# A change to a kernel

A Trainium2 kernel in raw Bass. Each change is traced through the code before it is run; then its result is given, and at the end why.

## The inputs

From the reference program:

~~~python
kernel_name = 'mk_adaln_attn_ffn_d2_seqx_r8_e5ee10'
~~~

The reference program's inputs, by name, type and shape:

~~~text
x: float32 [4, 256, 256]
fside_BxSxS_0: float32 [4, 256, 256]
cond_512: float32 [4, 64]
L0_cond_w: float32 [256]
L0_cond_u: float32 [256]
L0_attn_Wq: float32 [3072, 256]
L0_attn_Wk: float32 [3072, 256]
L0_attn_Wv: float32 [2048, 256]
L0_attn_Wo: float32 [256, 2048]
L0_cond2_w: float32 [256]
L0_cond2_u: float32 [256]
L0_ffn_w1: float32 [1024, 256]
L0_ffn_b1: float32 [1024]
L0_ffn_gamma: float32 [1024]
L0_ffn_beta: float32 [1024]
L0_ffn_w2: float32 [256, 1024]
L0_ffn_b2: float32 [256]
L1_cond_w: float32 [256]
L1_cond_u: float32 [256]
L1_attn_q_a_w: float32 [192, 256]
L1_attn_q_a_ln_w: float32 [192]
L1_attn_q_b_w: float32 [3072, 192]
L1_attn_kv_a_w: float32 [128, 256]
L1_attn_kv_a_ln_w: float32 [64]
L1_attn_kv_b_w: float32 [4096, 64]
L1_attn_o_w: float32 [256, 2048]
L1_attn_idx_wq_b_w: float32 [2048, 192]
L1_attn_idx_wk_w: float32 [128, 256]
L1_attn_idx_kn_w: float32 [128]
L1_attn_idx_kn_b: float32 [128]
L1_attn_idx_wproj_w: float32 [16, 256]
L1_cond2_w: float32 [256]
L1_cond2_u: float32 [256]
L1_ffn_W_up: float32 [1024, 256]
L1_ffn_W_gate: float32 [1024, 256]
L1_ffn_W_down: float32 [256, 1024]
~~~

## The kernel

This version passes the check below. Parts that the changes do not touch are left out, as marked.

~~~python
from contextlib import ExitStack
import numpy as np
import concourse.bass as bass
from concourse import mybir
F32 = mybir.dt.float32
F32R = mybir.dt.float32r
BF16 = mybir.dt.bfloat16
ACT = mybir.ActivationFunctionType
ALU = mybir.AluOpType
AX = mybir.AxisListType
P = 128
B, T, C = 4, 256, 256
N = B * T
NT = N // P
KC = C // P
# ... lines 16 to 22 left out
HALF = N // 2
MAGIC = 12582912.0
SWAP = [p ^ 16 for p in range(32)]
class Chain:
    def __init__(self, eng, sem):
        self.eng, self.sem, self.n, self.reg, self.k = eng, sem, 0, None, 0
    def did(self, ins):
        ins.then_inc(self.sem, 1)
        self.n += 1
        return ins
    def wait(self):
        self.eng.wait_ge(self.sem, self.n if self.reg is None else self.reg * self.k + self.n)
    def step(self, ins):
        self.did(ins)
# ... lines 37 to 40 left out
    def close(self, rounds):
        took = self.n + self.start * self.k - self.at
        assert took == self.k, f"the body takes {took} steps"
        self.n, self.reg = self.at + rounds * self.k, None
def pick(t, at, cols):
    if isinstance(at, int):
        return t[:, at, cols]
    return t[:, bass.ds(at, 1), cols].rearrange("p a n -> p (a n)")
def adaln_block(nc, a, out, stop=None, dbgo=None):
# ... lines 50 to 63 left out
    with ctx:
        keep = Arena(base0)
        gtok = keep("gtok", [P, 3 * KC, NT, P])
# ... lines 67 to 90 left out
        gbuf = [m(n, [P, HALF]) for n in ("nf", "nb", "df", "db", "euk", "dd")]
        nb, db = gbuf[1], gbuf[3]
# ... lines 93 to 102 left out
        ot = m("ot", [P, 2, N])
# ... lines 104 to 119 left out
        gbuf2 = [pre(n + "2", [P, HALF]) for n in ("nf", "nb", "df", "db", "euk", "dd")]
        assert pre.at <= at_end
        def gate_buffers(gu, prologue=False):
            return gbuf2 if prologue and gu % 2 else gbuf
# ... lines 124 to 211 left out
        ps = [ctx.enter_context(nc.psum_tensor(f"ps{i}", [P, 512], F32)) for i in range(8)]
        chunk_bank, score_bank, turn_bank, pv_bank = ps[0:2], ps[2:4], ps[4], ps[5:7]
# ... lines 214 to 228 left out
        s_euk, s_scan, s_dd, s_sums, s_gg, s_gused = (sem(n) for n in (
# ... lines 230 to 233 left out
        s_chunk, s_free = sem("chunk_ready"), [sem(f"chunk_bank{x}_free") for x in range(2)]
# ... lines 235 to 237 left out
        s_turn, s_pt, s_pv, s_o = (sem(n) for n in ("probs_turned", "pt_ready", "pv_ready", "o_ready"))
        s_x1 = sem("x1_added")
        s_rsum, s_rhi, s_ones = sem("rope_summed"), sem("rope_upper"), sem("ones_ready")
        s_gtok = sem("gtok_ready")
# ... lines 242 to 271 left out
        def barrier(eng, k):
            eng.drain().then_inc(phase, 1)
            eng.wait_ge(phase, 5 * k)
        LATENT = {2: (0,), 3: (1,), NT: (2, 3), NT + 1: (4, 5), NT + 2: (6, 7)}
        def skewed(eng, body, chain=None, k=0):
            for t in range(4):
                body(t, t % 2, lambda d, t=t: 0 <= t - d < NT)
            with eng.Fori(2, 4) as i:
                if chain:
                    chain.loop(i, 2, k)
                for x in range(2):
                    body(i * 2 + x, x, lambda d: True)
                if chain:
                    chain.close(2)
            for t in range(NT, NT + 3):
                body(t, t % 2, lambda d, t=t: 0 <= t - d < NT)
        def chunks(g, last):
# ... lines 289 to 302 stand in the diff
                for s in range(4):
                    for kind, w in front[s] + tail[s]:
                        places[h, kind, w] = n
                        n += 1
            return places, n
        PG, NG = numbered(True, False)
        P6, N6 = numbered(False, False)
        P7, N7 = numbered(False, True)
# ... lines 311 to 314 left out
        def chunk_at(i, h, kind, w):
            if not isinstance(i, int):
                return i * NG + (FIRST + PG[h, kind, w])
            if i < NGATED:
                return FIRST + i * NG + PG[h, kind, w]
            return FIRST + NGATED * NG + ((P6[h, kind, w]) if i == 6 else N6 + P7[h, kind, w])
        def bank_at(i, h, kind, w):
            return (PG if not isinstance(i, int) or i < NGATED else P6 if i == 6 else P7)[h, kind, w] % 2
        def uses_at(i, h, kind, w):
            if not isinstance(i, int):
                return i * (NG // 2) + (FIRST + PG[h, kind, w]) // 2
            return chunk_at(i, h, kind, w) // 2
        def pairs(eng, body, chain=None, k=0):
            with eng.Fori(0, NGATED) as i:
                if chain:
                    chain.loop(i, 0, k)
                body(i, True, False)
                if chain:
                    chain.close(NGATED)
            body(6, False, False)
            body(7, False, True)
        @block.sync
        def _(sp):
# ... lines 338 to 348 left out
            with sp.Fori(0, PAIRS - 1) as i:
                sp.wait_ge(s_whi, i * 2 + 1)
                sp.wait_ge(s_wlo, i * 2 + 1)
                sp.dma_start(wst[0][:, :, :], a["wqk0"][bass.ds(i * 2 + 2, 1), :, :, :].rearrange("a p k n -> (a p) k n")).then_inc(in_w[0], 16)
                sp.wait_ge(s_wvhi, i + 1)
                sp.wait_ge(s_wvlo, i + 1)
                sp.dma_start(wvst[:, :, :], a["wv0"][bass.ds(i + 1, 1), :, :, :].rearrange("a p k n -> (a p) k n")).then_inc(in_wv, 16)
                sp.wait_ge(s_whi, i * 2 + 2)
                sp.wait_ge(s_wlo, i * 2 + 2)
                sp.dma_start(wst[1][:, :, :], a["wqk0"][bass.ds(i * 2 + 3, 1), :, :, :].rearrange("a p k n -> (a p) k n")).then_inc(in_w[1], 16)
            sp.wait_ge(s_gused, 2 * NGATED + 1)
# ... lines 360 to 373 left out
            elif stop == 2:
# ... lines 375 to 399 left out
            with sp.Fori(0, PAIRS - 1) as i:
                for x in range(2):
                    sp.wait_ge(q_wlo, i * 2 + (x + 1))
                    sp.dma_start(wi[x][:, :, :], a["wi"][bass.ds(i * 2 + (2 + x), 1), :, :, :].rearrange("a p k n -> (a p) k n")).then_inc(in_q[x], 16)
            def attention_weights(i):
                for x in range(2):
                    sp.wait_ge(q_wlo, i * 2 + (H - 1 + x))
                    src = a["wq1"][i * 2 + x] if isinstance(i, int) else a["wq1"][bass.ds(i * 2 + x, 1), :, :, :].rearrange("a p k n -> (a p) k n")
                    sp.dma_start(wi[x][:, :, KVR:P], src).then_inc(in_q[x], 16)
# ... lines 409 to 422 left out
            with sp.Fori(0, 2) as n:
                for x in range(2):
                    sp.wait_ge(j_x, n * 2 + (x + 2))
                    sp.dma_start(out[:, bass.ds(n * 4 + 2 * x, 2), :], xo[x][:, :].rearrange("p (t c) -> p t c", t=2)).then_inc(j_out[x], 16)
# ... lines 427 to 429 left out
        def _(gp):
            ch = Chain(gp, pch)
            for t, val in ((ident, 0.0), (identb, 0.0), (half, -0.5)):
                ch.did(gp.memset(t[:, :], val))
            ch.did(gp.memset(clipc[:, 0:1], 1.0 - MAGIC))
            ch.did(gp.memset(clipc[:, 1:2], 2.0))
            ch.wait()
            for t in (ident, identb):
                gp.affine_select(out=t[:, :], in_=t[:, :], compare_op=ALU.not_equal, fill=1.0, base=0,
# ... lines 439 to 447 stand in the diff
                ch.did(gp.tensor_tensor(nf[:, :], nf[:, :], nb[:, :], ALU.add))
                gp.tensor_tensor(df[:, :], df[:, :], dd[:, :], ALU.add).then_inc(s_sums, 1)
            def split_w(x, hd):
                gp.wait_ge(s_whi, hd + 1)
                gp.tensor_tensor(wlo[x][:, :, :], wst[x][:, :, :], whi[x][:, :, :].bitcast(F32), ALU.subtract).then_inc(s_wlo, 1)
            def split_wv(i):
                gp.wait_ge(s_wvhi, i + 1)
# ... lines 455 to 460 left out
            for gu in range(2 * KC):
                bh, c = divmod(gu, KC)
                gate_sums(gu, kt[:, c, bh * HALF:(bh + 1) * HALF], True)
# ... lines 464 to 469 left out
            def body(i, g, last):
                if last:
                    gp.wait_ge(s_gused, 2 * NGATED + 1)
                    gp.memset(ones0[:, :], 1.0).then_inc(s_ones, 1)
                rope_sin(i * 4 + 2)
                if g:
                    gate_sums(i * 2 + 4, pick(kt, i % 2, slice(0, HALF)))
                if not last:
                    split_w(0, i * 2 + 2)
                    split_wv(i + 1)
                    rope_sin(i * 4 + 4)
                if g:
# ... lines 482 to 488 stand in the diff
            ch.step(gp.memset(wabs[QR - P:P, 1, :], 0.0))
            gp.wait_ge(in_e, 64)
            def steps(t, x, on):
                if on(1):
                    gp.wait_ge(e_ve, t)
                    gp.tensor_tensor(sm[1 - x][:, 9:10], sm[1 - x][:, 8:9], half[:, 0:1], ALU.pow).then_inc(e_rstd, 1)
                if on(2):
                    gp.tensor_tensor(xb[x][:, :], pick(xtok, t - 2, slice(0, C)), b2b[:, :], ALU.add).then_inc(e_xb, 1)
                if on(1):
                    gp.wait_ge(e_z, t)
                    ch.step(gp.tensor_tensor(hb[1 - x][:, :], hb[1 - x][:, :], gamb[:, :], ALU.mult))
                    gp.tensor_tensor(hb[1 - x][:, :], hb[1 - x][:, :], betb[:, :], ALU.add).then_inc(e_beta, 1)
# ... lines 501 to 519 left out
            ch.did(gp.memset(acc[:, :, :], 0.0))
            ch.did(gp.memset(causb[:, :, :], 0.0))
# ... lines 522 to 528 left out
            def rope_q(n, x, w, tab, first=False):
                gp.wait_ge(q_front, (n * 4) + (2 * w + 2))
                ch.step(gp.tensor_tensor(ish[w][:, :], ish[w][:, :], tab[:, :], ALU.mult))
                if not first:
                    gp.wait_ge(q_scores, (n * 4) - 3)
                gp.tensor_tensor(iq[x][:, w * HALF:(w + 1) * HALF], ish[w][:, :], it1[w][:, :], ALU.add).then_inc(q_ready, 1)
# ... lines 535 to 558 left out
            for k in range(3):
                gp.wait_ge(j_clip, 2 * k + 2)
                gp.tensor_scalar(wt[k][:, :], uround[:, :], -1.0, 1.0, ALU.mult, ALU.add).then_inc(j_tern, 1)
# ... lines 562 to 574 left out
        def _(act):
# ... lines 576 to 584 left out
            def gate_exp(gu, prologue=False):
                euk = gate_buffers(gu, prologue)[4]
                act.wait_ge(s_ukmin, gu + 1)
                act.activation(euk[:, :], euk[:, :], ACT.Exp).then_inc(s_euk, 1)
            def split_w(x, hd):
                act.wait_ge(in_w[x], (hd - x) * 8 + 16)
                act.wait_ge(s_wused, hd + 1)
                act.activation(whi[x][:, :, :], wst[x][:, :, :], ACT.Copy).then_inc(s_whi, 1)
            def split_wv(i):
                act.wait_ge(in_wv, i * 16 + 16)
                act.wait_ge(s_wvused, i + 1)
                act.activation(wvhi[:, :, :], wvst[:, :, :], ACT.Copy).then_inc(s_wvhi, 1)
            def copy_chunk(g, bank, dst, done, scale=1.0, src=None):
                act.wait_ge(s_chunk, g + 1)
                src = chunk_bank[bank][:, :] if src is None else src
                act.activation(dst, src, ACT.Copy, scale=scale).then_inc(done, 1)
                act.drain().then_inc(s_free[bank], 1)
            QS = DN ** -0.5
            def qkv_chunk(g, bank, x, kind, w):
                if kind == "q":
                    copy_chunk(g, bank, qn[x][:, w * HALF:(w + 1) * HALF], s_qk, QS)
                elif kind == "k":
                    copy_chunk(g, bank, kn[x][:, w * HALF:(w + 1) * HALF], s_qk)
                else:
                    copy_chunk(g, bank, v[:, 2 * w:2 * w + 2, :].rearrange("p a b -> p (a b)"), s_v)
            def rope_upper(rn, x, w):
                act.wait_ge(s_rsum, rn + w + 1)
                s = slice(w * HALF, (w + 1) * HALF)
                lo, hi = slice(0, DR), slice(DR, P)
                act.activation(qr[x][lo, s], rt1[w][lo, :], ACT.Copy)
                act.activation(kr[x][hi, s], rt1[w][hi, :], ACT.Copy)
                if x == 0:
                    act.activation(qr[x][hi, s], rt1[w][lo, :], ACT.Copy)
                else:
                    act.activation(kr[x][lo, s], rt1[w][hi, :], ACT.Copy)
                act.drain().then_inc(s_rhi, 1)
# ... lines 621 to 626 left out
            def upper_y(gu):
                bh, c = divmod(gu, KC)
                cols = slice(bh * HALF, (bh + 1) * HALF)
                act.wait_ge(s_y, gu + 1)
                act.activation(yhi[:, c, cols], y32[:, c, cols], ACT.Copy).then_inc(s_yhi, 1)
            def first_chunk(n):
                kind, w = FIRST_CHUNKS[n]
                if kind != "r":
                    qkv_chunk(n, n % 2, 0, kind, w)
            gate_exp(0, True)
# ... lines 637 to 640 left out
            gate_exp(1, True)
# ... lines 642 to 644 left out
            gate_exp(2, True)
            upper_y(1)
            gate_exp(3, True)
# ... lines 648 to 654 left out
            rope_upper(0, 0, 0)
            for n in range(5, FIRST):
                first_chunk(n)
                if n == 7:
                    rope_upper(0, 0, 1)
                    exps(0, 0)
            def gate_copy(gu, ci, bh):
                act.wait_ge(s_sums, gu)
                for src, r in ((ekv, nb), (ek, db)):
# ... lines 664 to 669 stand in the diff
                    act.wait_ge(s_abs, k)
                act.activation(wround[:, :], wtern[k][:, :], ACT.Abs, accum_out=wsum[:, k:k + 1]).then_inc(s_abs, 1)
            def ternary_round(k):
                act.wait_ge(s_wscale, k + 1)
                act.wait_ge(s_abs, 2)
                if k:
                    act.wait_ge(s_tern, k)
                act.activation(wround[:, :], wtern[k][:, :], ACT.Copy, bias=MAGIC, scale=wrec[:, k:k + 1]).then_inc(s_round, 1)
            def body(i, g, last):
                for h, (front, tail) in enumerate(chunks(g, last)):
                    for s in range(4):
                        if s == 2 and not g:
                            (ternary_round if last else ternary_abs)(h)
# ... lines 683 to 711 stand in the diff
                return
            def latent_copy(n):
                act.wait_ge(s_hw, n + 1)
                bank = ps[n % 2]
                if n < 4:
                    k, g8 = n % 2, n // 2
                    rows = P if k == 0 else QR - P
                    act.activation(wabs[0:rows, k, g8 * 512:(g8 + 1) * 512], bank[0:rows, :], ACT.Copy).then_inc(s_hwc, 1)
                else:
                    act.activation(wvo[:, 2 * (n - 4):2 * (n - 4) + 2, :].rearrange("p a b -> p (a b)"), bank[:, :], ACT.Copy).then_inc(s_hwc, 1)
            def steps(t, x, on):
                if isinstance(t, int) and t == NT:
                    act.wait_ge(in_f, 16 * 7)
                    act.activation(wfhi[:, :, :], wfst[:, :, :], ACT.Copy).then_inc(f_w, 1)
                if on(0):
                    act.wait_ge(e_scale, t + 1)
                    act.activation(y[x][:, :], y[x][:, :], ACT.Copy, bias=MAGIC, scale=sm[x][:, 2:3]).then_inc(e_qm, 1)
# ... lines 729 to 731 left out
                if on(0):
                    act.wait_ge(e_qt, t + 1)
                    act.activation(yqt[x][:, :, :].rearrange("p a b -> p (a b)"), qturn[x][:, 0:C], ACT.Copy).then_inc(e_qtc, 1)
# ... lines 735 to 738 left out
                if on(2):
                    act.wait_ge(e_scale2, t - 1)
                    act.activation(hb[x][:, :], hb[x][:, :], ACT.Copy, bias=MAGIC, scale=sm[x][:, 18:19]).then_inc(e_qm2, 1)
                if on(2):
                    act.wait_ge(e_qt2, t - 1)
                    act.activation(hqt[x][:, :, :].rearrange("p a b -> p (a b)"), turn2[:, :], ACT.Copy).then_inc(e_qtc2, 1)
# ... lines 745 to 752 left out
            def fsteps(t, x, on):
                o = 1 - x
                if on(0):
                    act.activation(fsg[x][:, :], pick(xtok, t, slice(0, C)), ACT.Sigmoid).then_inc(f_sig, 1)
# ... lines 757 to 760 left out
                if on(0):
                    act.wait_ge(f_yt, t + 1)
                    act.activation(fyhi[x][:, :, :].rearrange("p a b -> p (a b)"), fturn[x][:, 0:C], ACT.Copy).then_inc(f_hi, 1)
                if on(3):
                    act.wait_ge(f_t, t - 2)
                    cols = bass.ds((t - 3) * P, P)
                    act.activation(ikt[:, cols], fout[o][:, 3 * P:4 * P], ACT.Copy)
                    act.activation(qrhi[:, 0, cols], fout[o][:, 0:P], ACT.Copy, scale=lnw[:, 0:1])
                    act.activation(qrhi[0:QR - P, 1, cols], fout[o][0:QR - P, P:2 * P], ACT.Copy, scale=lnw[0:QR - P, 1:2])
                    act.drain().then_inc(f_hi2, 1)
                if on(1):
                    act.wait_ge(f_rstd, t)
                    act.activation(qrs[o][:, :], fp[o][:, 0:QR], ACT.Copy, scale=fs[o][:, 12:13]).then_inc(f_qrs, 1)
                    act.activation(pick(iw, t - 1, slice(0, H)), fp[o][:, 448:464], ACT.Copy, scale=H ** -0.5).then_inc(f_free, 1)
                    act.wait_ge(f_ki, t)
                    act.activation(pick(vl, t - 1, slice(0, KVR)), ki[o][:, 0:KVR], ACT.Copy).then_inc(f_vl, 1)
            skewed(act, fsteps)
            def split_q(n, x):
                act.wait_ge(in_q[x], (n - x) * 8 + 16)
                act.wait_ge(q_wused, n + 1)
                act.activation(wihi[x][:, :, :], wi[x][:, :, :], ACT.Copy).then_inc(q_whi, 1)
# ... lines 782 to 788 left out
            def stage_q(m, x):
                act.wait_ge(in_q[x], (m - x) * 8 + 16 + 8 * H)
                act.wait_ge(q_wlo, m + (H - 1))
                act.activation(wi[x][:, :, 0:KVR], pick_k(wabs, m), ACT.Copy).then_inc(q_abs, 1)
                act.wait_ge(q_abs, m + 2)
                split_q(m + H, x)
            def pick_k(t, m):
                return t[:, :, bass.ds(m * KVR, KVR)] if not isinstance(m, int) else t[:, :, m * KVR:(m + 1) * KVR]
# ... lines 797 to 809 left out
            def weight_round(k):
# ... lines 811 to 813 left out
                act.activation(uround[:, :], ust[:, :], ACT.Copy, bias=MAGIC, scale=wrec[:, 2 + k:3 + k]).then_inc(j_round, 1)
# ... lines 815 to 829 left out
            def exps1(u, x):
                act.wait_ge(a_negmax, u + 1)
                for q, cols in enumerate((slice(0, P), slice(P, 384))):
                    last = act.activation(p1[x][:, cols], score_bank[x][:, cols], ACT.Exp, bias=negm1[x][:, q:q + 1],
# ... lines 834 to 836 left out
            def turned_copy(u, x):
                act.wait_ge(a_turn, u + 1)
                act.activation(pt1[x][:, :], turn_bank[:, 0:384], ACT.Copy).then_inc(a_pt, 1)
            def out_copy(u, h, s):
                rows = slice(h * 64, h * 64 + 64)
                act.wait_ge(a_pv, u + 1)
                act.activation(ot1[rows, s * T:(s + 1) * T], pv_bank[s % 2][rows, 0:T], ACT.Copy).then_inc(a_o, 1)
            def attention_body(i, first, last):
                for h in range(2):
                    for s in range(4):
# ... lines 847 to 850 left out
                        if not (first and h == 0 and s == 0):
# ... lines 852 to 863 left out
            for g in range(4):
                act.wait_ge(j_yt, g + 1)
                act.activation(yhi[:, :, g * T:(g + 1) * T], ps[g][:, :].rearrange("p (c n) -> p c n", c=KC), ACT.Copy).then_inc(j_hi, 1)
            with act.Fori(0, 2) as n:
                for f in range(NF + 1):
# ... lines 869 to 871 left out
                    if f > 0:
                        act.wait_ge(j_h, n * NF + f)
                        act.activation(hhi[:, f - 1, :], h32[(f - 1) % 2][:, :], ACT.Copy).then_inc(j_hhi, 1)
        @block.vector
        def _(dve):
# ... lines 877 to 881 left out
            dve.tensor_reduce(tf[:, :], condb[:, :, :], AX.X, ALU.add).then_inc(s_tf, 1)
            dve.wait_ge(s_tf, 2)
            ch.step(dve.tensor_scalar(tf[:, :], tf[:, :], 1.0, None, ALU.add))
            ch.step(dve.reciprocal(tf[:, :], tf[:, :]))
            ch.did(dve.tensor_scalar(dfac[:, :], tf[:, :], 0.5, 0.5, ALU.mult, ALU.add))
            ch.did(dve.tensor_scalar(gate[:, :], tf[:, :], 0.2, 0.8, ALU.mult, ALU.add))
            ch.wait()
            dve.wait_ge(s_decay, 1)
            for b in range(B):
                ch.did(dve.tensor_scalar(decay[:, :, b], ew[:, :], dfac[:, b:b + 1], None, ALU.mult))
            for c in range(KC):
                dve.wait_ge(s_ek, c + 1)
                ch.did(dve.tensor_tensor(ekv[:, c, :], ek[:, c, :], kt[:, c, :], ALU.mult))
            ch.wait()
# ... lines 896 to 904 stand in the diff
                    bw = slice((j + 1) * T - 1, j * T - 1 if j else None, -1)
                    for src, f, r in ((ekv, nf, nb), (ek, df, db)):
# ... lines 907 to 913 stand in the diff
                dve.tensor_scalar(euk[:, :], pick(kt, ci, slice(bh * HALF, (bh + 1) * HALF)), u, 30.0,
                                  ALU.add, ALU.min).then_inc(s_ukmin, 1)
            def gate_dd(gu, ci, bh, bufs=gbuf):
                euk, dd = bufs[4:]
                s = slice(bh * HALF, (bh + 1) * HALF)
                dve.wait_ge(s_euk, gu + 1)
                dve.tensor_tensor(dd[:, :], euk[:, :], pick(ek, ci, s), ALU.subtract).then_inc(s_dd, 1)
            def gate_den(gu, bufs=gbuf):
                df = bufs[2]
                dve.wait_ge(s_sums, gu + 1)
                ch.step(dve.tensor_scalar(df[:, :], df[:, :], 1e-8, None, ALU.max))
            def gate_reciprocal(j, bufs=gbuf):
                df = bufs[2]
                ch.step(dve.reciprocal(df[:, j * T:(j + 1) * T], df[:, j * T:(j + 1) * T]))
            def gate_factor(dst, bufs=gbuf):
                return dve.tensor_tensor(dst, bufs[0][:, :], bufs[2][:, :], ALU.mult)
            def rope_front(g, bank, w):
                dve.wait_ge(s_chunk, g + 1)
                dve.tensor_tensor(rt1[w][:, :], chunk_bank[bank][:, :], tabc[:, :], ALU.mult)
                dve.stream_shuffle(rsh[w][:, :], chunk_bank[bank][:, :], SWAP).then_inc(s_shuf, 1)
                dve.drain().then_inc(s_free[bank], 1)
            def gated_y(gu):
                bh, c = divmod(gu, KC)
                dve.wait_ge(s_sig, 1)
                for b in range(2 * bh, 2 * bh + 2):
                    cs = slice(b * T, (b + 1) * T)
                    dve.scalar_tensor_tensor(y32[:, c, cs], xt[:, c, cs], gate[:, b:b + 1], y32[:, c, cs], ALU.mult, ALU.mult)
                dve.drain().then_inc(s_y, 1)
            def lower_y(gu):
                bh, c = divmod(gu, KC)
                cs = slice(bh * HALF, (bh + 1) * HALF)
                dve.wait_ge(s_yhi, gu + 1)
                dve.tensor_tensor(ylo[:, c, cs], y32[:, c, cs], yhi[:, c, cs].bitcast(F32), ALU.subtract).then_inc(s_ylo, 1)
            for gu in range(2 * KC + 2):
                if gu < 2 * KC:
                    bh, c = divmod(gu, KC)
                    z = gate_buffers(gu, True)
                    gate_ukmin(c, c, bh, z)
# ... lines 952 to 958 stand in the diff
                    rope_front(0, 0, 0)
                if 0 < gu <= 2 * KC:
                    bh, c = divmod(gu - 1, KC)
                    z = gate_buffers(gu - 1, True)
                    gate_den(gu - 1, z)
                    gate_reciprocal(0, z)
                    gate_reciprocal(1, z)
                    ch.step(gate_factor(y32[:, c, bh * HALF:(bh + 1) * HALF], z))
                    gated_y(gu - 1)
            def rope_back(rn, w):
                dve.wait_ge(s_t2, rn + w + 1)
                dve.tensor_tensor(rt1[w][:, :], rt1[w][:, :], rsh[w][:, :], ALU.add).then_inc(s_rsum, 1)
            def rope_lower(rn, x, w):
                dve.wait_ge(s_rhi, rn + w + 1)
                s = slice(w * HALF, (w + 1) * HALF)
                lo, hi = slice(0, DR), slice(DR, P)
# ... lines 975 to 978 left out
                dve.drain().then_inc(s_rope, 1)
# ... lines 980 to 1002 left out
            def ternary_clip(k):
                dve.wait_ge(s_round, k + 1)
                ch.step(dve.tensor_scalar(wround[:, :], wround[:, :], -MAGIC, 1.0, ALU.add, ALU.min))
                dve.tensor_scalar((w1q, w2q)[k][:, :, :].rearrange("p a b -> p (a b)"), wround[:, :], -1.0, None, ALU.max).then_inc(s_tern, 1)
            def body(i, g, last):
                for h, (front, tail) in enumerate(chunks(g, last)):
                    rn = i * 4 + (2 + 2 * h)
                    ropes = ("r", 0) in front[0]
                    for s in range(4):
                        u = i * 8 + (4 * h + s)
                        more = not (last and h == 1 and s == 3)
                        if more:
                            negmax(u + 1, (s + 1) % 2)
                        dve.wait_ge(s_turn, u + 1)
# ... lines 1017 to 1025 stand in the diff
                            rope_front(chunk_at(i, h, "r", 1), bank_at(i, h, "r", 1), 1)
                        if ropes and s == 1:
                            rope_back(rn, 0)
                            rope_back(rn, 1)
                        if ropes and s >= 2:
                            rope_lower(rn, 1 - h, s - 2)
                        for kind, w in front[s] + tail[s]:
                            if kind == "o":
                                bank = bank_at(i, h, kind, w)
                                dve.wait_ge(s_chunk, chunk_at(i, h, kind, w) + 1)
                                xs = xtok[:, 2 * w:2 * w + 2, :].rearrange("p a b -> p (a b)")
                                dve.tensor_tensor(xs, chunk_bank[bank][:, :], xs, ALU.add).then_inc(s_x1, 1)
                                dve.drain().then_inc(s_free[bank], 1)
                        if last and h == 0 and s == 0:
                            ternary_scales()
                        if last and s == 3:
                            ternary_clip(h)
                        if g:
                            gu = i * 2 + (4 + h)
# ... lines 1045 to 1053 stand in the diff
            pairs(dve, body, ch, 14)
            barrier(dve, 1)
            if stop == 1:
                return
            dve.wait_ge(in_e, 64)
            def quant_scale(src, s_, at, done):
                ch.step(dve.tensor_reduce(s_[:, at:at + 1], src, AX.X, ALU.max, apply_absolute_value=True))
                ch.step(dve.tensor_scalar(s_[:, at + 1:at + 2], s_[:, at:at + 1], 1e-5, 1.0 / 127.0, ALU.max, ALU.mult))
                dve.reciprocal(s_[:, at + 2:at + 3], s_[:, at + 1:at + 2]).then_inc(done, 1)
            def gated(dst, src, t, L, b, n_):
                gcol = gate[:, b:b + 1] if isinstance(b, int) else gate[:, bass.ds(b, 1)]
                fac = gtok[:, 2 * L:2 * L + 2, t:t + 1, :] if isinstance(t, int) else gtok[:, 2 * L:2 * L + 2, bass.ds(t, 1), :]
                return dve.scalar_tensor_tensor(dst.rearrange("p (l n) -> p l n", l=2), src.rearrange("p (l n) -> p l n", l=2), gcol,
# ... lines 1067 to 1069 left out
            def steps(t, x, on):
                o = 1 - x
                if on(0):
                    dve.wait_ge(e_sig, t + 1)
                    ch.step(gated(y[x][:, :], pick(sga, t, slice(0, C)), t, 0, tile_batch(t), 0))
                    quant_scale(y[x][:, :], sm[x], 0, e_scale)
                if on(1):
                    dve.wait_ge(e_h, t)
                    ch.step(dve.tensor_scalar(sm[o][:, 3:4], sm[o][:, 1:2], wmean[:, 0:1], None, ALU.mult))
                    for n in range(2):
                        last = dve.scalar_tensor_tensor(hb[o][:, n * 512:(n + 1) * 512], ffn1[o][n][:, :], sm[o][:, 3:4],
                                                        b1b[:, n * 512:(n + 1) * 512], ALU.mult, ALU.add)
                    last.then_inc(e_hb, 1)
                if on(0):
                    dve.wait_ge(e_qm, t + 1)
                    dve.tensor_scalar(yq[x][:, :], y[x][:, :], -MAGIC, None, ALU.add).then_inc(e_q, 1)
                if on(1):
                    dve.wait_ge(e_gelu, t)
                    for n in range(2):
                        ch.did(dve.bn_stats(sm[o][:, 32 + 6 * n:38 + 6 * n], hb[o][:, n * 512:(n + 1) * 512]))
# ... lines 1090 to 1092 left out
                    dve.tensor_scalar(sm[o][:, 8:9], sm[o][:, 7:8], 1e-5, None, ALU.add).then_inc(e_ve, 1)
                if on(3):
# ... lines 1095 to 1097 left out
                    dve.scalar_tensor_tensor(pick(xtok, t - 3, slice(0, C)), ffn2[o][:, 0:C], sm[o][:, 19:20], xb[o][:, :],
                                             ALU.mult, ALU.add).then_inc(e_x2, 1)
# ... lines 1100 to 1105 left out
                if on(2):
                    dve.wait_ge(e_qm2, t - 1)
                    dve.tensor_scalar(hq[x][:, :], hb[x][:, :], -MAGIC, None, ALU.add).then_inc(e_q2, 1)
                    ch.did(dve.tensor_scalar(sm[x][:, 19:20], sm[x][:, 17:18], wmean[:, 1:2], None, ALU.mult))
# ... lines 1110 to 1114 left out
            def fsteps(t, x, on):
# ... lines 1116 to 1119 left out
                if on(1):
# ... lines 1121 to 1128 left out
                    ch.did(dve.tensor_scalar(s_[:, 8:9], s_[:, 0:1], 1.0 / QR, 1e-6, ALU.mult, ALU.add))
                    ch.did(dve.tensor_scalar(s_[:, 9:10], s_[:, 1:2], 1.0 / KVR, 1e-6, ALU.mult, ALU.add))
                    dve.tensor_scalar(s_[:, 10:11], s_[:, 3:4], 1e-6, None, ALU.add).then_inc(f_bn, 1)
# ... lines 1132 to 1135 left out
                if on(3):
                    dve.wait_ge(f_hi2, t - 2)
                    cols = bass.ds((t - 3) * P, P)
                    for k, rows in ((0, P), (1, QR - P)):
                        dve.scalar_tensor_tensor(qrlo[0:rows, k, cols], fout[o][0:rows, k * P:(k + 1) * P], lnw[0:rows, k:k + 1],
                                                 qrhi[0:rows, k, cols].bitcast(F32), ALU.mult, ALU.subtract)
                    ch.did(dve.tensor_copy(kct[:, cols], fout[o][:, 2 * P:3 * P]))
                if on(1):
                    s_, k_ = fs[o], ki[o]
                    dve.wait_ge(f_rstd, t)
                    ch.did(dve.tensor_scalar(k_[:, P:2 * P], fp[o][:, 320:448], s_[:, 2:3], s_[:, 14:15], ALU.subtract, ALU.mult))
                    ch.did(dve.tensor_copy(k_[:, KVR:P], fp[o][:, 256:320]))
                    ch.did(dve.scalar_tensor_tensor(k_[:, 0:KVR], fp[o][:, QR:QR + KVR], s_[:, 13:14], kvw[:, :], ALU.mult, ALU.mult))
                    ch.wait()
                    ch.step(dve.tensor_tensor(k_[:, P:2 * P], k_[:, P:2 * P], ikw[:, :], ALU.mult))
                    ch.step(dve.tensor_tensor(k_[:, P:2 * P], k_[:, P:2 * P], ikb[:, :], ALU.add))
# ... lines 1152 to 1155 left out
                    for n, (src, tb) in enumerate(((ra, 0), (rb, 1), (ra, 1), (rb, 0))):
                        ch.did(dve.tensor_tensor(r4[n], src, tab[tb], ALU.mult))
                    ch.wait()
                    dve.tensor_tensor(ra, r4[0], r4[1], ALU.subtract)
                    dve.tensor_tensor(rb, r4[2], r4[3], ALU.add).then_inc(f_ki, 1)
# ... lines 1161 to 1165 left out
            def front_q(n, w, tab, first=False):
                dve.wait_ge(q_chunk, n * 2 + (w + 1))
                if not first:
                    dve.wait_ge(q_ready, n * 2 + w - 1)
                dve.tensor_tensor(it1[w][:, :], chunk_bank[w][:, :], tab[:, :], ALU.mult).then_inc(q_front, 1)
                dve.stream_shuffle(ish[w][:, :], chunk_bank[w][:, :], SWAP).then_inc(q_front, 1)
            def accumulate(n, s):
                dve.wait_ge(i_relu, n * 4 + (s + 5))
                dve.wait_ge(i_acc, n * 8 + (2 * s + 2))
                for q, (cols, width) in enumerate(((slice(0, P), P), (slice(P, 384), T))):
                    tt = 2 * s + q
                    wcol = iw[:, tt, n:n + 1] if isinstance(n, int) else iw[:, tt, bass.ds(n, 1)]
                    dve.scalar_tensor_tensor(acc[:, tt, 0:width], rl[s][:, cols], wcol, acc[:, tt, 0:width],
                                             ALU.mult, ALU.add).then_inc(i_acc, 1)
# ... lines 1180 to 1199 left out
            for r in range(TOPK // 8):
                for tt in range(NT):
                    ch.did(dve.max(top8[:, tt, :], acc[:, tt, 0:widths[tt]]))
                ch.wait()
                for tt in range(NT):
                    ch.did(dve.match_replace(acc[:, tt, 0:widths[tt]], top8[:, tt, :], acc[:, tt, 0:widths[tt]], -3.3e38))
                ch.wait()
                if r % 3 == 0:
                    k = r // 3
                    c0 = slice(2 + k, 3 + k)
                    dve.wait_ge(j_tot, k + 1)
                    ch.step(dve.tensor_scalar(wmean[:, c0], out_bank[:, c0], 1.0 / (C * F), 1e-8, ALU.mult, ALU.add))
# ... lines 1212 to 1216 left out
            def negmax1(u, x):
                dve.wait_ge(q_scores, u + (4 * H + 1))
                for q, cols in enumerate((slice(0, P), slice(P, 384))):
                    last = dve.tensor_reduce(negm1[x][:, q:q + 1], score_bank[x][:, cols], AX.X, ALU.max, negate=True)
                    ch.did(last)
                dve.drain().then_inc(a_negmax, 1)
            def normalise1(u, x):
                dve.wait_ge(a_exp, u * 2 + 2)
                ch.step(dve.reciprocal(rsum1[x][:, :], sums1[x][:, :]))
                for q, cols in enumerate((slice(0, P), slice(P, 384))):
                    dve.tensor_scalar(p1[x][:, cols], p1[x][:, cols], rsum1[x][:, q:q + 1], None, ALU.mult).then_inc(a_norm, 1)
            negmax1(0, 0)
            normalise1(0, 0)
            def add_out(i, w):
                dve.wait_ge(a_out, i * 4 + (w + 1))
                xs = xtok[:, 2 * w:2 * w + 2, :].rearrange("p a b -> p (a b)")
                dve.tensor_tensor(xs, out_bank[:, :], xs, ALU.add).then_inc(a_x, 1)
            def attention_body(i, first, last):
                for h in range(2):
                    n = i * 2 + (H + h)
                    for s in range(4):
# ... lines 1238 to 1245 left out
                        if h == 0 and s < 2 and not first:
# ... lines 1247 to 1261 left out
            for g in range(4):
                dve.wait_ge(j_hi, g + 1)
                cols = slice(g * T, (g + 1) * T)
                dve.tensor_tensor(ylo[:, :, cols], ps[g][:, :].rearrange("p (c n) -> p c n", c=KC),
                                  yhi[:, :, cols].bitcast(F32), ALU.subtract).then_inc(j_lo, 1)
            dve.sem_inc(j_x, 1)
            with dve.Fori(0, 2) as n:
# ... lines 1269 to 1274 left out
                for x in range(2):
                    dve.wait_ge(j_down, n * 2 + (x + 1))
                    dve.wait_ge(j_out[x], n * 16 + 16)
                    xs = xtok[:, bass.ds(n * 4 + 2 * x, 2), :].rearrange("p t c -> p (t c)")
                    dve.scalar_tensor_tensor(xo[x][:, :], down_bank[x][:, :], wmean[:, 4:5], xs, ALU.mult, ALU.add).then_inc(j_x, 1)
        @block.tensor
        def _(pe):
            pe.sem_inc(s_free[0], 1)
            pe.sem_inc(s_free[1], 1)
            pe.sem_inc(s_gused, 1)
            pe.wait_ge(s_const, 2)
            PASSES = ((whi, yhi), (wlo, yhi), (whi, ylo))
            def project(g, bank, uses, x, kind, w, pair=None):
                pe.wait_ge(s_free[bank], uses + 1)
                out_ = chunk_bank[bank]
# ... lines 1290 to 1297 left out
                elif kind == "v":
# ... lines 1299 to 1306 left out
                elif kind == "o":
                    for j in range(2):
                        tt = 2 * w + j
                        for h in range(2):
                            wh = pick(wo, pair * 2 + h, slice(0, C))
                            last = pe.matmul(out_[:, j * 256:(j + 1) * 256], ot[:, h, tt * P:(tt + 1) * P], wh,
# ... lines 1313 to 1317 left out
            def scores(u, hd, x, b):
# ... lines 1319 to 1321 left out
                for q in range(2):
                    qs = slice(b * T + q * P, b * T + (q + 1) * P)
                    ks = slice(b * T, (b + 1) * T)
# ... lines 1325 to 1336 left out
            def pv(u, pair, h, b):
                pe.wait_ge(s_pt, u + 1)
                pe.wait_ge(s_v, pair * 4 + (b + 1))
                for k in range(2):
                    last = pe.matmul(pv_bank[b % 2][:, 0:T], v[:, 2 * b + k, h * DN:(h + 1) * DN],
                                     pt[b % 2][:, k, :], start=(k == 0), stop=(k == 1))
                last.then_inc(s_pv, 1)
            pe.wait_ge(s_wlo, 1)
            pe.wait_ge(s_wvlo, 1)
            for n, (kind, w) in enumerate(FIRST_CHUNKS):
                pe.wait_ge(s_ylo, KC * (w if kind in "rqk" else w // 2) + KC)
                if n == 8:
                    pe.drain().then_inc(s_wused, 1)
                    scores(0, 0, 0, 0)
                project(n, n % 2, n // 2, 0, kind, w)
            pe.drain().then_inc(s_wvused, 1)
            def body(i, g, last):
# ... lines 1354 to 1357 left out
                for h, (front, tail) in enumerate(chunks(g, last)):
# ... lines 1359 to 1361 left out
                            pe.wait_ge(s_wvlo, i + 2)
                    for s in range(4):
                        u = i * 8 + (4 * h + s)
                        if s < 3:
                            scores(u + 1, i * 2 + h, h, s + 1)
                        elif not (last and h == 1):
                            scores(u + 1, i * 2 + (h + 1), 1 - h, 0)
                        turn(u, s % 2)
# ... lines 1370 to 1387 stand in the diff
            barrier(pe, 1)
            if stop == 1:
                return
            def latent_products(n):
                pe.wait_ge(in_hw, 16)
                if n >= 2:
                    pe.wait_ge(s_hwc, n - 1)
# ... lines 1395 to 1465 left out
            def project_q(n, x, w, first=False):
                pe.wait_ge(q_wlo, n + 1)
                if not first:
                    pe.wait_ge(q_front, n * 4 + (2 * w - 2))
                cols = slice(w * HALF, (w + 1) * HALF)
                k = 0
                for c, rows in ((0, P), (1, QR - P)):
                    for wt_, qt_ in ((wihi, qrhi), (wilo, qrhi), (wihi, qrlo)):
                        last = pe.matmul(chunk_bank[w][:, :], wt_[x][0:rows, c, :], qt_[0:rows, c, cols], start=(k == 0), stop=(k == 5))
                        k += 1
                last.then_inc(q_chunk, 1)
                if w == 1:
                    pe.drain().then_inc(q_wused, 1)
# ... lines 1479 to 1500 left out
            def scores1(u, n, x, s, first=False):
                pe.wait_ge(q_ready, n * 2 + (1 if s < 2 else 2))
                if first:
# ... lines 1504 to 1515 left out
            def pv1(u, h, s):
                rows = slice(h * 64, h * 64 + 64)
                bank = pv_bank[s % 2]
                pe.matmul(bank[rows, 0:T], vl[:, 2 * s, :], pt1[s % 2][:, 0:T], start=True, stop=False)
                pe.matmul(bank[rows, P:T], vl[:, 2 * s + 1, :], pt1[s % 2][:, T:384], start=False, stop=True).then_inc(a_pv, 1)
            def attention_body(i, first, last):
                for h in range(2):
                    n = i * 2 + (H + h)
                    for s in range(4):
                        u = i * 8 + (4 * h + s)
                        if s < 3:
                            scores1(u + 1, n, h, s + 1, first and h == 0)
                        elif not (last and h == 1):
                            scores1(u + 1, n + 1, 1 - h, 0)
                        pe.wait_ge(a_norm, u * 2 + 2)
                        before = not (first and h == 0 and s == 0)
                        if before:
                            pe.wait_ge(a_pt, u)
                        for c, cols in enumerate((slice(0, P), slice(P, T), slice(T, 384))):
                            t_ = pe.transpose(turn_bank[:, c * P:(c + 1) * P], p1[s % 2][:, cols], ident[:, :])
# ... lines 1536 to 1540 left out
                        if h == 0 and s < 2 and not first:
# ... lines 1542 to 1544 left out
            def project_out(i, w):
# ... lines 1546 to 1548 left out
                for j in range(2):
                    tt = 2 * w + j
                    last = pe.matmul(out_bank[:, j * C:(j + 1) * C], ot1[:, tt * P:(tt + 1) * P], pick(wvo, i, slice(0, C)),
# ... lines 1552 to 1572 left out
            def down(n, f):
# ... lines 1574 to 1576 left out
                for j in range(4):
                    cols = slice((j % 2) * C, (j % 2 + 1) * C)
                    for ht in (hhi, hlo):
                        last = pe.matmul(down_bank[j // 2][:, cols], ht[:, f, j * P:(j + 1) * P], wt[2][:, f * C:(f + 1) * C],
# ... lines 1581 to 1584 left out
            with pe.Fori(0, 2) as n:
                for f in range(NF):
                    if f >= 2:
                        pe.wait_ge(j_h, n * NF + (f - 1))
                    for k, bank in ((0, up_bank), (1, gate_bank)):
                        m = 0
                        for c in range(KC):
                            for yt in (yhi, ylo):
                                last = pe.matmul(bank[f % 2][:, :], wt[k][:, c * F + f * P:c * F + (f + 1) * P],
                                                 yt[:, c, bass.ds(n * HALF, HALF)], start=(m == 0), stop=(m == 3))
# ... lines 1595 to 1609 left out
def host_arrays(i):
# ... lines 1611 to 1621 left out
    for h in range(H):
# ... lines 1623 to 1625 left out
        heads.append(_chan(rows))
# ... lines 1627 to 1680 left out
~~~

## The check

Each version is built for the chip and then run in the instruction-level simulator with its race detector on. The run must end, and the outputs must be finite and agree with the reference within bounds. A version can fail by a data race, a semaphore race, a deadlock, NaN or inf, wrong values, a read of memory that it has not written, or a refusal by the build. The simulator fills memory that was never written with NaN and refuses most reads of bytes that still belong to an earlier tile.

## Change 1, to the kernel above

~~~diff
--- before.py
+++ after.py
@@ -289,14 +289,12 @@
             qk = [[("r", 0), ("r", 1)], [("q", 0), ("k", 0)], [("q", 1), ("k", 1)], []]
             gc = [("g", 0)] if g else []
             first = [list(x) for x in qk]
-            first[3] += gc
             second = [list(x) if not last else [] for x in qk]
-            second[3] += gc
             for s in range(1, 4):
                 second[s].append(("o", s - 1))
             tail = [[] if last else [("v", s)] for s in range(4)]
-            tail[3].append(("o", 3))
-            return [(first, [[]] * 4), (second, tail)]
+            tail[3] += [("o", 3)] + gc
+            return [(first, [[], [], [], gc]), (second, tail)]
         def numbered(g, last):
             n, places = 0, {}
             for h, (front, tail) in enumerate(chunks(g, last)):
@@ -439,9 +437,11 @@
                                  pattern=[[-1, P]], channel_multiplier=1).then_inc(s_const, 1)
             def gate_sums(gu, kcols, prologue=False):
                 nf, nb, df, db, euk, dd = gate_buffers(gu, prologue)
-                gp.wait_ge(s_scan, gu + 1)
-                ch.did(gp.tensor_tensor(nf[:, :], nf[:, :], nb[:, :], ALU.add))
-                ch.did(gp.tensor_tensor(df[:, :], df[:, :], db[:, :], ALU.add))
+                for j in range(2):
+                    gp.wait_ge(s_scan, gu * 2 + (j + 1))
+                    cols = slice(j * T, (j + 1) * T)
+                    ch.did(gp.tensor_tensor(nf[:, cols], nf[:, cols], nb[:, cols], ALU.add))
+                    ch.did(gp.tensor_tensor(df[:, cols], df[:, cols], db[:, cols], ALU.add))
                 gp.wait_ge(s_dd, gu + 1)
                 ch.wait()
                 ch.step(gp.tensor_tensor(nb[:, :], dd[:, :], kcols, ALU.mult))
@@ -482,7 +482,7 @@
                     gate_sums(i * 2 + 5, pick(kt, i % 2, slice(HALF, N)))
                 if not last:
                     split_w(1, i * 2 + 3)
-            pairs(gp, body, ch, 8)
+            pairs(gp, body, ch, 12)
             barrier(gp, 1)
             if stop == 1:
                 return
@@ -664,6 +664,15 @@
                     act.activation(r[:, :], pick(src, ci, slice(bh * HALF, (bh + 1) * HALF)), ACT.Copy)
                 act.drain().then_inc(s_rev, 1)
             gate_copy(4, 0, 0)
+            def evict(i, h, kind, w):
+                gi, bank = chunk_at(i, h, kind, w), bank_at(i, h, kind, w)
+                if kind in "qk":
+                    qkv_chunk(gi, bank, 1 - h, kind, w)
+                elif kind == "v":
+                    qkv_chunk(gi, bank, 0, kind, w)
+                elif kind == "g":
+                    dst = gtok[:, bass.ds(i, 1), 4 * h:4 * h + 4, :].rearrange("p l t n -> p (l t) n")
+                    copy_chunk(gi, bank, dst, s_gtok, src=chunk_bank[bank][:, :].rearrange("p (t n) -> p t n", t=4))
             def ternary_abs(k):
                 act.wait_ge(in_t0[k], 16)
                 if k:
@@ -683,29 +692,23 @@
                         u = i * 8 + (4 * h + s)
                         if not (last and h == 1 and s == 3):
                             exps(u + 1, (s + 1) % 2)
+                        if g and s == 0:
+                            gate_exp(i * 2 + (4 + h))
+                        for kind, w in front[s]:
+                            evict(i, h, kind, w)
+                        if s in (1, 2) and not (last and h == 1):
+                            rope_upper(i * 4 + (2 + 2 * h), 1 - h, s - 1)
+                        act.wait_ge(s_pv, u + 1)
+                        act.activation(ot[:, h, s * T:(s + 1) * T], pv_bank[s % 2][:, 0:T], ACT.Copy).then_inc(s_o, 1)
                         if h == 0 and s == 0 and not last:
                             split_w(0, i * 2 + 2)
                             split_wv(i + 1)
                         if h == 1 and s == 1 and not last:
                             split_w(1, i * 2 + 3)
-                        if g and s == 0:
-                            gate_exp(i * 2 + (4 + h))
-                        for kind, w in front[s]:
-                            gi, bank = chunk_at(i, h, kind, w), bank_at(i, h, kind, w)
-                            if kind in "qk":
-                                qkv_chunk(gi, bank, 1 - h, kind, w)
-                            if kind == "g":
-                                dst = gtok[:, bass.ds(i, 1), 4 * h:4 * h + 4, :].rearrange("p l t n -> p (l t) n")
-                                copy_chunk(gi, bank, dst, s_gtok, src=chunk_bank[bank][:, :].rearrange("p (t n) -> p t n", t=4))
-                        if s in (1, 2) and not (last and h == 1):
-                            rope_upper(i * 4 + (2 + 2 * h), 1 - h, s - 1)
-                        act.wait_ge(s_pv, u + 1)
-                        act.activation(ot[:, h, s * T:(s + 1) * T], pv_bank[s % 2][:, 0:T], ACT.Copy).then_inc(s_o, 1)
+                        for kind, w in tail[s]:
+                            evict(i, h, kind, w)
                         if g and s == 3:
                             gate_copy(i * 2 + (5 + h), i % 2 if h == 0 else (i + 1) % 2, 1 - h)
-                        for kind, w in tail[s]:
-                            if kind == "v":
-                                qkv_chunk(chunk_at(i, h, kind, w), bank_at(i, h, kind, w), 0, kind, w)
             pairs(act, body)
             barrier(act, 1)
             if stop == 1:
@@ -896,9 +899,9 @@
             def cols(t, ci, b, rev):
                 s = slice((b + 1) * T - 1, b * T - 1 if b else None, -1) if rev else slice(b * T, (b + 1) * T)
                 return pick(t, ci, s)
-            def gate_scans(lc, ci, bh, bufs=gbuf):
+            def gate_scans(lc, ci, bh, batches=(0, 1), bufs=gbuf):
                 nf, nb, df, db, euk, dd = bufs
-                for j in range(2):
+                for j in batches:
                     b = 2 * bh + j
                     dk = pick(decay, lc, slice(b, b + 1)).broadcast_to([P, T])
                     fw = slice(j * T, (j + 1) * T)
@@ -907,7 +910,7 @@
                         dve.tensor_tensor_scan(f[:, fw], dk, cols(src, ci, b, False), 0.0, ALU.mult, ALU.add)
                         back = cols(src, ci, b, True) if isinstance(ci, int) else r[:, bw]
                         last = dve.tensor_tensor_scan(r[:, bw], dk, back, 0.0, ALU.mult, ALU.add)
-                last.then_inc(s_scan, 1)
+                    last.then_inc(s_scan, 1)
             def gate_ukmin(lc, ci, bh, bufs=gbuf):
                 euk = bufs[4]
                 u = par[:, 1, lc:lc + 1] if isinstance(lc, int) else par[:, 1, bass.ds(lc, 1)]
@@ -952,7 +955,7 @@
                 if gu > 1:
                     lower_y(gu - 2)
                 if gu < 2 * KC:
-                    gate_scans(c, c, bh, z)
+                    gate_scans(c, c, bh, bufs=z)
                     gate_dd(gu, c, bh, z)
                 if gu == 3:
                     dve.wait_ge(in_tab, 32)
@@ -1017,9 +1020,6 @@
                         dve.tensor_copy(pt[s % 2][:, :, :].rearrange("p a b -> p (a b)"), turn_bank[:, :]).then_inc(s_pt, 1)
                         if ropes and s == 0:
                             rope_front(chunk_at(i, h, "r", 0), bank_at(i, h, "r", 0), 0)
-                        if g and s == 2:
-                            gate_den(i * 2 + (4 + h))
-                            gate_reciprocal(0)
                         if more:
                             normalise(u + 1, (s + 1) % 2)
                         if ropes and s == 0:
@@ -1045,9 +1045,14 @@
                             if s == 0:
                                 gate_ukmin(i + 2, i % 2, h)
                                 dve.wait_ge(s_rev, i * 2 + (1 + h))
-                                gate_scans(i + 2, i % 2, h)
+                                gate_scans(i + 2, i % 2, h, (0,))
+                            elif s == 1:
                                 gate_dd(gu, i % 2, h)
-                            if s == 2:
+                                gate_scans(i + 2, i % 2, h, (1,))
+                            elif s == 2:
+                                gate_den(gu)
+                                gate_reciprocal(0)
+                            else:
                                 gate_reciprocal(1)
                                 dve.wait_ge(s_gused, i * 2 + (1 + h))
                                 gate_factor(gg[:, :]).then_inc(s_gg, 1)
@@ -1370,18 +1375,18 @@
                         for kind, w in front[s]:
                             if kind == "o":
                                 pe.wait_ge(s_o, i * 8 + (4 + w + 1))
-                            if kind == "g":
-                                pe.wait_ge(s_gg, i * 2 + (1 + h))
                             project(0, bank_at(i, h, kind, w), uses_at(i, h, kind, w), 1 - h, kind, w, i)
-                            if kind == "g":
-                                pe.drain().then_inc(s_gused, 1)
                             if (kind, w) == ("k", 1):
                                 pe.drain().then_inc(s_wused, 1)
                         pv(u, i, h, s)
                         for kind, w in tail[s]:
                             if kind == "o":
                                 pe.wait_ge(s_o, i * 8 + (4 + w + 1))
+                            if kind == "g":
+                                pe.wait_ge(s_gg, i * 2 + (1 + h))
                             project(0, bank_at(i, h, kind, w), uses_at(i, h, kind, w), 0, kind, w, i)
+                            if kind == "g":
+                                pe.drain().then_inc(s_gused, 1)
                             if (kind, w) == ("v", 3):
                                 pe.drain().then_inc(s_wvused, 1)
             pairs(pe, body)
~~~

### Trace

1. Inventory, in diff order.
   - `chunks`: `("g",0)` moves from the front of s=3 to the tail of s=3, for both h. In the second half it goes behind `("v",3)` and `("o",3)`.
   - GP `gate_sums`: four half-width adds on nf/nb/df/db, with waits `s_scan` at gu*2+1 and gu*2+2. The GP chain constant goes from 8 to 12.
   - ACT: new `evict`. `split_w` and `split_wv` move behind the `ot` copy, and the tail now runs before `gate_copy`.
   - DVE: `gate_scans` takes `batches` and increments `s_scan` per batch. The prologue passes `bufs=z`.
   - DVE body: scans of batch 0 at s=0, dd and batch 1 at s=1, den and reciprocal 0 at s=2, reciprocal 1 and factor at s=3.
   - PE: the `s_gg` wait and `s_gused` drain follow g into the tail loop.

2. Chunk numbering. The gated h=0 list gives r0 0, r1 1, q0 2, k0 3, q1 4, k1 5, g 6. For h=1: r0 7, r1 8, v0 9, q0 10, k0 11, o0 12, v1 13, q1 14, k1 15, o1 16, v2 17, o2 18, v3 19, o3 20, g 21. NG is 22, still even, so `i * (NG // 2)` holds. The ungated lists have 20 and 10 entries. `tail[3] +=` extends a list built per element, and `[[], [], [], gc]` is only read. PE issues front, then pv, then tail, which is the numbering order.

3. Does an `s_free` count admit a chunk early? Chunk 21 is bank 1 and needs the frees through 19 (v3, ACT). Chunk 20 needs 18 (o2, DVE). The next pair's r0 is chunk 22 on bank 0 and needs 20 (o3, DVE). r1 is 23 and needs 21 (g, ACT). Each wait equals the initial increment plus every earlier use of that bank, so ACT and DVE cannot substitute for each other.

4. `s_scan` counts. `last.then_inc(s_scan, 1)` now sits inside `for j in batches`, after the inner src loop. The prologue covers gu 0..3 with the default `(0, 1)`: total 8. In the body at i=0, h=0 (gu=4), DVE gives 9 at s=0 and 10 at s=1; GP waits 9 then 10. At i=3, h=1, gu=11 the waits are 23 and 24. At i=5, h=1, gu=15 they are 31 and 32, and DVE has made 8+24=32. The counts agree.

5. Can GP race the second batch? After the first increment GP reads and writes nf, df columns 0..255 and reads nb, db there; `fw` and `bw` of batch 1 lie in 256..511. GP writes all of nb in `nb = dd * kcols` only after the second scan wait, the dd wait and `ch.wait()`. The last scan's increment stands for the earlier scans of its batch, since the Trainium skill gives the VectorE queue as strict FIFO. No overlap is left.

6. GP chain total. Eight for two calls means four steps per call; two adds become four, so six per call and twelve per body. The constant agrees. DVE's gate steps are still den, reciprocal 0, reciprocal 1 per h, so 14 stands.

7. Buffer reuse between gu and gu+1. dd is rewritten by `gate_dd` at s=1 of the next h; `gate_den` at s=2 has already waited `s_sums` gu+1, after GP read dd. nf and df are rewritten by scans after the same engine's `gate_factor`. nb and db are refilled by `gate_copy`, which waits `s_sums` at gu+1 for the old gu; GP had waited for both scan increments first. The next scans wait `s_rev` i*2+1+h before batch 0, and one copy covers both halves, so batch 1 at s=1 reads written bytes. euk is overwritten by ukmin after the previous dd consumed it in DVE order, with chain waits between.

8. Does anything cycle within a half? At s=0 DVE reaches `gate_ukmin` after `normalise(u+1)`, for which ACT runs `exps` first; ACT then runs `gate_exp`. DVE's `gate_dd` at s=1 needs that exp, already ahead in ACT. `rope_back` precedes `gate_dd`, so ACT's `rope_upper` at s=1 is fed. At s=2 DVE waits `s_sums`; for h=0 GP needs only DVE s=1. For h=1 GP must first finish `split_w(0)`, `split_wv` and `rope_sin`: the first two come from ACT h=0 s=0, the third from DVE h=1 s=0. No wait points forward.

9. Step s=3, h=1. PE order: scores(u+1), turn, o2, pv, v3, o3, g. DVE performs the o2 and o3 adds, then reciprocal 1, then waits `s_gused` i*2+2, supplied by h=0's g, and increments `s_gg` to i*2+2. PE's g waits exactly that and nothing DVE needs earlier is behind it. ACT: exps, pv wait, ot copy, v3, g eviction, `gate_copy`. o3 waits `s_o` i*8+8, which comes from the ot copy ahead of v3. The chain ends.

10. Moved ACT weight splits. `split_w(0)` at h=0 s=0 now follows `s_pv` u+1; PE needs head 2i+2 only in h=1. `split_w(1)` at h=1 s=1 serves the next pair. The pre-increments of `s_wused` are in lines left out, but its threshold and producers are unaltered. Later placement cannot create an early write to whi, and the SP loop waits whi and wlo, so reload stays behind the reads.

11. v overwrite and `evict`. For h=1 s=w ACT waits `s_pv` u+1 before evicting v w, which writes blocks 2w and 2w+1, just read by pv of b=w. The q/k destination keeps 1-h. The g destination keeps `bass.ds(i, 1)` and runs only inside the Fori; r and o fall through.

12. End of gated loop. Both `s_gused` waiters need 13 = 1 + 12. The increment is now later, so SP's reload and GP's `ones0` memset are no less protected. The final unused `gate_copy(16)` still follows g's eviction as before; the SP lines after that wait are left out. PE's `project` receives x=0 rather than 1-h for g; its g branch is left out, but the source is the single `gg`, which has no parity. DVE writes gg after `s_gused`, and PE drains before that increment.

13. Weighing. The riskiest new access is GP's half-width add on nf/df while DVE scans the other half; the column split and the gu*2+(j+1) waits close it. The next is g in the tail, closed by steps 2, 3 and 9. What remains is the left-out g branch and any hidden `s_scan` waiter. The forecast is a pass.

Verdict before the run: it passes the check (chance of passing: 86 in 100).

### Result

The version passed the check.

## Why change 1 passed

A near version deadlocked:

~~~text
DeadlockException: Deadlock detected!
simulate(): machine quiescent with 7 timeline(s) still parked — deadlock:
  Core 0: DVE waits for PE, PE waits for DVE.
  The program has branches, so an instruction said to be still to come may never run.
  Core 0: DVE is stuck at I-2742 (TensorTensor, kernel.py:1037): chunk_ready (Sem133) is 30 and must be >= 32. PE I-4767 (Matmult, kernel.py:1300) adds 1 on each pass of its loop, and PE is stuck in that loop at I-5136; 51 more instructions would add to it.
[cut]
~~~

From that version to this one:

~~~diff
--- before.py
+++ after.py
@@ -294,5 +294,5 @@
                 second[s].append(("o", s - 1))
             tail = [[] if last else [("v", s)] for s in range(4)]
-            tail[3] += gc + [("o", 3)]
+            tail[3] += [("o", 3)] + gc
             return [(first, [[], [], [], gc]), (second, tail)]
         def numbered(g, last):
~~~

The tightest place is the end of the second half, s=3. DVE walks `front[s] + tail[s]` and, for `("o", 3)`, waits `s_chunk` and adds into `xtok`. Only afterwards does it reach `gate_factor(gg[:, :]).then_inc(s_gg, 1)`. PE holds back g with `pe.wait_ge(s_gg, i * 2 + (1 + h))`. PE must therefore project o3 before g, and `tail[3] += [("o", 3)] + gc` gives that order. DVE's later wait for `s_gused` is met by the first half's g.

The near version had `gc + [("o", 3)]`, giving v3 19, g 20, o3 21 within a pair. PE then stops at g for `s_gg` while DVE stops at o3 for `s_chunk`, one stage before it would make `s_gg`. The message shows this gap: `chunk_ready` is 30 and must be 32, so two chunks, g and o3, are missing. The numbers fit the first pair with FIRST = 10 (inferred, its value is not printed): 10 + 21 + 1 = 32, with everything through v3 finished at 30. That PE's I-5136 is the `s_gg` wait is likely, since the message does not say what it waits for.

The rule comes from the code: each engine runs its own program in order, and two orders that cross over two semaphores cannot proceed.

The trace in hindsight. The forecast was right. Step 9 decided it: "DVE performs the o2 and o3 adds, then reciprocal 1", and PE's g has "nothing DVE needs earlier" behind it. The near run fails at exactly that crossing once the two entries swap.

Recounted: 22, 20 and 10 chunks, `s_scan` waits 23/24 and 31/32, GP chain 12, `s_gused` 13.

Steps 10 and 12 leaned in part on left-out lines (the remaining `s_wused` producers, the g branch of `project`). The pass settles these doubts for the simulator, along with a hidden `s_scan` waiter. The chip was not run.

To carry over. When a chunk moves within a list that several engines walk, compare for each consumer what it must wait for in that list before it produces the moved chunk's input, and check that the producer issues those chunks first.
